# A change to a kernel

A Trainium2 kernel in Tile. Each change is traced through the code before it is run; then its result is given, and at the end why.

## The reference

~~~python
import numpy as np
import jax
import jax.numpy as jnp
def _softmax(x, axis=-1):
    return jax.nn.softmax(x, axis=axis)
def _gelu(x):
    return jax.nn.gelu(x, approximate=True)
def _silu(x):
    return jax.nn.silu(x)
def _sigmoid(x):
    return jax.nn.sigmoid(x)
def _layernorm(x, axis=-1, eps=1e-05):
    m = jnp.mean(x, axis=axis, keepdims=True)
    v = jnp.var(x, axis=axis, keepdims=True)
    return (x - m) / jnp.sqrt(v + eps)
def _scatter_add(tgt, idx, src, axis=0):
    return tgt.at[idx].add(src)
def _segment_sum(src, seg, n):
    return jax.ops.segment_sum(src, seg, n)
kernel_name = 'mk_seq_postln_d1_jaxref_r4_92fd38'
def setup_inputs(seed: int=0):
    np.random.seed(seed)
    _w = jnp.asarray
    def _L0_attn_setup():
        import jax, jax.numpy as jnp
        import numpy as np
        EMBED_DIM = 256
        PROJ_DIM = 64
        key = jax.random.key(seed)
        kx, kq, kk = jax.random.split(key, 3)
        x = jax.random.normal(kx, (8, 1024, EMBED_DIM), dtype=jnp.float32)
        scale = 1.0 / PROJ_DIM ** 0.5
        q_proj = jax.random.normal(kq, (EMBED_DIM, PROJ_DIM), dtype=jnp.float32) * scale
        k_proj = jax.random.normal(kk, (EMBED_DIM, PROJ_DIM), dtype=jnp.float32) * scale
        return {'x': x, 'q_proj': q_proj, 'k_proj': k_proj}
    _L0_attn_in = _L0_attn_setup()
    def _L0_ffn_setup():
        import jax, jax.numpy as jnp
        import numpy as np
        B, S, D, H, E, F, K = (2, 256, 256, 16, 8, 1024, 2)
        EPS = 1e-05
        def _layernorm(x, g, b):
            mu = jnp.mean(x, axis=-1, keepdims=True)
            var = jnp.mean(jnp.square(x - mu), axis=-1, keepdims=True)
            return (x - mu) * jax.lax.rsqrt(var + EPS) * g + b
        key = jax.random.key(seed)
        ks = jax.random.split(key, 12)
        w = lambda k, shape: jax.random.normal(k, shape, dtype=jnp.float32) * 0.02
        return {'x': jax.random.normal(ks[0], (B, S, D), dtype=jnp.float32), 'ln1_g': jnp.ones((D,), jnp.float32), 'ln1_b': jnp.zeros((D,), jnp.float32), 'ln2_g': jnp.ones((D,), jnp.float32), 'ln2_b': jnp.zeros((D,), jnp.float32), 'Wq': w(ks[1], (D, D)), 'Wk': w(ks[2], (D, D)), 'Wv': w(ks[3], (D, D)), 'Wo': w(ks[4], (D, D)), 'Wg': w(ks[5], (D, E)), 'W1': w(ks[6], (E, D, F)), 'b1': jnp.zeros((E, F), jnp.float32), 'W2': w(ks[7], (E, F, D)), 'b2': jnp.zeros((E, D), jnp.float32)}
    _L0_ffn_in = _L0_ffn_setup()
    _d = {'L0_attn_x': _L0_attn_in['x'], 'L0_attn_q_proj': _L0_attn_in['q_proj'], 'L0_attn_k_proj': _L0_attn_in['k_proj'], 'L0_ffn_ln1_g': _L0_ffn_in['ln1_g'], 'L0_ffn_ln1_b': _L0_ffn_in['ln1_b'], 'L0_ffn_ln2_g': _L0_ffn_in['ln2_g'], 'L0_ffn_ln2_b': _L0_ffn_in['ln2_b'], 'L0_ffn_Wq': _L0_ffn_in['Wq'], 'L0_ffn_Wk': _L0_ffn_in['Wk'], 'L0_ffn_Wv': _L0_ffn_in['Wv'], 'L0_ffn_Wo': _L0_ffn_in['Wo'], 'L0_ffn_Wg': _L0_ffn_in['Wg'], 'L0_ffn_W1': _L0_ffn_in['W1'], 'L0_ffn_b1': _L0_ffn_in['b1'], 'L0_ffn_W2': _L0_ffn_in['W2'], 'L0_ffn_b2': _L0_ffn_in['b2']}
    _x0 = _d['L0_attn_x']
    _d['L0_attn_x'] = jax.random.normal(jax.random.fold_in(jax.random.key(seed), 1), (1, 4096, 256), dtype=_x0.dtype)
    del _x0
    return _d
def reference(L0_attn_x, L0_attn_q_proj, L0_attn_k_proj, L0_ffn_ln1_g, L0_ffn_ln1_b, L0_ffn_ln2_g, L0_ffn_ln2_b, L0_ffn_Wq, L0_ffn_Wk, L0_ffn_Wv, L0_ffn_Wo, L0_ffn_Wg, L0_ffn_W1, L0_ffn_b1, L0_ffn_W2, L0_ffn_b2):
    def _L0_attn_ref(x, q_proj, k_proj):
        import jax, jax.numpy as jnp
        import numpy as np
        EMBED_DIM = 256
        PROJ_DIM = 64
        q_prime = jnp.exp(jnp.einsum('bld,de->ble', x, q_proj))
        k_prime = jnp.exp(jnp.einsum('bld,de->ble', x, k_proj))
        kv = jnp.einsum('ble,bld->bed', k_prime, x)
        num = jnp.einsum('ble,bed->bld', q_prime, kv)
        z = 1.0 / (jnp.sum(q_prime, axis=-1, keepdims=True) + 1e-08)
        return num * z
    def _L0_ffn_ref(x, ln1_g, ln1_b, ln2_g, ln2_b, Wq, Wk, Wv, Wo, Wg, W1, b1, W2, b2):
        import jax, jax.numpy as jnp
        import numpy as np
        B, S, D, H, E, F, K = (2, 256, 256, 16, 8, 1024, 2)
        EPS = 1e-05
        def _layernorm(x, g, b):
            mu = jnp.mean(x, axis=-1, keepdims=True)
            var = jnp.mean(jnp.square(x - mu), axis=-1, keepdims=True)
            return (x - mu) * jax.lax.rsqrt(var + EPS) * g + b
        Bb, Ss, Dd = x.shape
        Dh = Dd // H
        h = _layernorm(x, ln1_g, ln1_b)
        q = (h @ Wq).reshape(Bb, Ss, H, Dh)
        k = (h @ Wk).reshape(Bb, Ss, H, Dh)
        v = (h @ Wv).reshape(Bb, Ss, H, Dh)
        scores = jnp.einsum('bqhd,bkhd->bhqk', q, k) / jnp.sqrt(jnp.float32(Dh))
        attn = jax.nn.softmax(scores, axis=-1)
        ctx = jnp.einsum('bhqk,bkhd->bqhd', attn, v).reshape(Bb, Ss, Dd)
        x = x + ctx @ Wo
        m = _layernorm(x, ln2_g, ln2_b)
        xt = m.reshape(-1, Dd)
        T = xt.shape[0]
        probs = jax.nn.softmax(xt @ Wg, axis=-1)
        wts, idx = jax.lax.top_k(probs, K)
        wts = wts / jnp.sum(wts, axis=-1, keepdims=True)
        h1 = jax.nn.gelu(jnp.einsum('td,edf->etf', xt, W1) + b1[:, None, :])
        ye = jnp.einsum('etf,efd->etd', h1, W2) + b2[:, None, :]
        sel = ye[idx, jnp.arange(T)[:, None], :]
        moe_out = jnp.sum(wts[..., None] * sel, axis=1).reshape(Bb, Ss, Dd)
        return x + moe_out
    x = L0_attn_x
    x = _layernorm(x + _L0_attn_ref(x, L0_attn_q_proj, L0_attn_k_proj), axis=-1)
    x = _layernorm(x + _L0_ffn_ref(x, L0_ffn_ln1_g, L0_ffn_ln1_b, L0_ffn_ln2_g, L0_ffn_ln2_b, L0_ffn_Wq, L0_ffn_Wk, L0_ffn_Wv, L0_ffn_Wo, L0_ffn_Wg, L0_ffn_W1, L0_ffn_b1, L0_ffn_W2, L0_ffn_b2), axis=-1)
    return x
_drawn_inputs = setup_inputs
def setup_inputs(seed=0):
    import zlib
    import numpy as np
    out = dict(_drawn_inputs(seed))
    spreads = {'L0_ffn_ln1_g': (1.0, 0.6),
     'L0_ffn_ln1_b': (0.0, 0.8),
     'L0_ffn_ln2_g': (1.0, 0.6),
     'L0_ffn_ln2_b': (0.0, 0.409),
     'L0_ffn_b1': (0.0, 0.618),
     'L0_ffn_b2': (0.0, 0.1)}
    factors = {'L0_ffn_Wq': 8.0, 'L0_ffn_Wk': 8.0}
    for name, (base, spread) in spreads.items():
        noise = np.random.default_rng([zlib.crc32(name.encode()), seed]).standard_normal(out[name].shape)
        drawn = base * np.exp(spread * noise) if base else spread * noise
        out[name] = jnp.asarray(drawn.astype(out[name].dtype))
    for name, factor in factors.items():
        out[name] = (out[name] * factor).astype(out[name].dtype)
    return out
~~~

## The kernel

This version passes the check below. Parts that the changes do not touch are left out, as marked.

~~~python
from collections import deque
from contextlib import ExitStack
import concourse.bass as bass
import concourse.tile as tile
from concourse import mybir
from concourse.bass import ds
from concourse.masks import make_identity
from concourse._compat import with_exitstack
F32 = mybir.dt.float32
F16 = mybir.dt.float16
I32 = mybir.dt.int32
U32 = mybir.dt.uint32
AF = mybir.ActivationFunctionType
ALU = mybir.AluOpType
AX = mybir.AxisListType
PSUM = bass.MemoryType.PSUM
DRAM = bass.MemoryType.DRAM
@with_exitstack
def kernel_body(
    ctx: ExitStack,
    tc: tile.TileContext,
    x: bass.AP,
    q_proj: bass.AP,
    k_proj: bass.AP,
    ln1_g: bass.AP,
    ln1_b: bass.AP,
    ln2_g: bass.AP,
    ln2_b: bass.AP,
    wq: bass.AP,
    wk: bass.AP,
    wv: bass.AP,
    wo: bass.AP,
    wg: bass.AP,
    w1: bass.AP,
    b1: bass.AP,
    w2: bass.AP,
    b2: bass.AP,
    out: bass.AP,
):
    nc = tc.nc
    P = 128
    N, D = x.shape
    NT = N // P
    CH = 512
    NC = N // CH
    TPC = CH // P
    H, DH = 16, 16
    NP = H // 2
    NG = 4
    E = wg.shape[1]
    F = w1.shape[2]
    FT = F // P
    KD = D // P
    LR = q_proj.shape[1]
    EPS = 1e-5
    MS = 32768.0
# ... lines 57 to 62 stand in the diff
    NGRP = NC * NG
    dram = ctx.enter_context(tc.tile_pool(name="dram", bufs=1, space=DRAM))
    cp = ctx.enter_context(tc.tile_pool(name="cp", bufs=1))
    qh_d = dram.tile([2, P, N], F16, name="qh_d")
    ql_d = dram.tile([2, P, N], F16, name="ql_d")
    kh_d = dram.tile([2, P, N], F16, name="kh_d")
    kl_d = dram.tile([2, P, N], F16, name="kl_d")
    x2_d = dram.tile([N, D], F32, name="x2_d")
    list_d = dram.tile([NLIST, 1], I32, name="list_d")
    y_d = dram.tile([2 * N, D], F32, name="y_d")
    w1s_d = dram.tile([E, 2, P, KD, F], F16, name="w1s_d")
    w2s_d = dram.tile([E, 2, P, FT, D], F16, name="w2s_d")
    sc_d = dram.tile([E, P, KD + FT], F32, name="sc_d")
    ident = cp.tile([P, P], F32, name="ident")
    make_identity(nc, ident)
    ident16 = cp.tile([P, P], F16, name="ident16")
    nc.vector.tensor_copy(ident16, ident)
    ones = cp.tile([P, P], F32, name="ones")
    nc.vector.memset(ones, 1.0)
    tri = cp.tile([P, P], F32, name="tri")
    nc.gpsimd.affine_select(
        tri, ones, pattern=[[1, P]], compare_op=ALU.is_gt, fill=0.0, base=0, channel_multiplier=-1
    )
    mhalf = cp.tile([P, 8], F32, name="mhalf")
    nc.vector.memset(mhalf, -0.5)
    iota_i = cp.tile([P, E], I32, name="iota_i")
# ... lines 89 to 94 stand in the diff
    nc.gpsimd.iota(code, pattern=[[2 * P, NT], [1, 2]], base=0, channel_multiplier=2)
    lnp = cp.tile([P, 4, KD], F32, name="lnp")
    wo_sb = cp.tile([P, KD, D], F32, name="wo_sb")
    wg_sb = cp.tile([P, KD, E], F32, name="wg_sb")
    wts = cp.tile([P, NT, 2], F32, name="wts")
    mainst = ExitStack()
    mp = mainst.enter_context(tc.tile_pool(name="mp", bufs=1))
    xs = cp.tile([P, NT, D], F32, name="xs")
    ks = mp.tile([P, NP, N], F16, name="ks")
    vs = mp.tile([P, NT, H * VW + 16], F32, name="vs")
    qsz = [mp.tile([P, 4, CH], F16, name=f"qsz{i}") for i in range(4)]
    for t in qsz:
        nc.gpsimd.memset(t, 0.0)
    nc.gpsimd.memset(vs, 1.0)
    czero = mp.tile([2, CH], F16, name="czero")
    nc.vector.memset(czero, 0.0)
    smp = mainst.enter_context(tc.tile_pool(name="smp", bufs=2))
    ps1st = ExitStack()
    def rstd(dst, var):
        n = var.shape[1]
        nc.vector.tensor_scalar(dst, var, EPS, None, ALU.add)
        nc.gpsimd.tensor_tensor(dst, dst, mhalf[:, :n], ALU.pow)
    def half_exponent(v, up, down):
        nc.vector.tensor_scalar(
            up.bitcast(I32), v.bitcast(I32), 1, 0x3F800000, ALU.logical_shift_right, ALU.bitwise_and
        )
        nc.vector.tensor_scalar(up.bitcast(I32), up.bitcast(I32), 64 << 23, None, ALU.add)
        nc.vector.tensor_scalar(down.bitcast(I32), up.bitcast(I32), -1, 254 << 23, ALU.mult, ALU.add)
    pha = ExitStack()
    wp = pha.enter_context(tc.tile_pool(name="wp", bufs=1))
    ckst = wp.tile([16, CH], F16, name="ckst")
# ... lines 126 to 129 left out
    wq_sb = wp.tile([P, KD, D], F32, name="wq_sb")
    wk_sb = wp.tile([P, KD, D], F32, name="wk_sb")
    wv_sb = wp.tile([P, KD, D], F32, name="wv_sb")
    for t, src in ((qkp[:, :, :LR], q_proj), (qkp[:, :, LR:], k_proj)):
        nc.sync.dma_start(t, src.rearrange("(c p) n -> p c n", p=P))
    for c in range(NC):
        nc.sync.dma_start(
            xs[:, c * TPC : (c + 1) * TPC, :],
            x[c * CH : (c + 1) * CH, :].rearrange("(j p) d -> p j d", p=P),
        )
    for t, src in ((wq_sb, wq), (wk_sb, wk), (wv_sb, wv), (wo_sb, wo), (wg_sb, wg)):
        nc.sync.dma_start(t, src.rearrange("(c p) n -> p c n", p=P))
# ... lines 142 to 154 left out
    with tc.tile_pool(name="a1", bufs=2) as a1, tc.tile_pool(name="a1p", bufs=2, space=PSUM) as a1p:
# ... lines 156 to 180 left out
        for c in range(NC):
# ... lines 182 to 184 left out
            for kt in range(KD):
                pt = a1p.tile([P, CH], F32, name="pt")
# ... lines 187 to 211 left out
    a2 = pha.enter_context(tc.tile_pool(name="a2", bufs=2))
    ps1 = ps1st.enter_context(tc.tile_pool(name="ps1", bufs=3, space=PSUM))
    a2pst = ExitStack()
    a2p = a2pst.enter_context(tc.tile_pool(name="a2p", bufs=1, space=PSUM))
    def load_q(G):
        qc, g = divmod(G, NG)
        dst = qsz[G % 4].rearrange("p (a b) n -> p a b n", b=2)
# ... lines 219 to 231 left out
    def s1_tile(G, hq, kc):
        hl, qt = divmod(hq, TPC)
# ... lines 234 to 236 left out
        s1 = ps1.tile([P, CH], F32, name="s1")
# ... lines 238 to 243 left out
    def front_a(c):
        xc = xs[:, c * TPC : (c + 1) * TPC, :]
        f = fst[c] = {
            "mv": a2.tile([P, 2, TPC, 2], F32, name="mv", bufs=3),
            "rs": a2.tile([P, 2, TPC], F32, name="rs", bufs=3),
            "nb": a2.tile([P, 2, TPC], F32, name="nb", bufs=3),
# ... lines 250 to 274 left out
    def norm(f, i, dst, src):
        rs, nb = f["rs"][:, i, :], f["nb"][:, i, :]
# ... lines 277 to 281 left out
    def front_b(c):
# ... lines 283 to 292 left out
        f["xh"] = a2.tile([P, TPC, D], F32, name="xh")
        norm(f, 1, f["xh"], xc)
        yield
    def front_t(c):
        xh = fst.pop(c)["xh"]
        hT = a2.tile([P, KD, CH], F32, name="hT")
        hTs[c] = hT
        for kt in range(KD):
            pt = a2p.tile([P, CH], F32, name="pp", bufs=3)
# ... lines 302 to 309 left out
        for w, scale, hi_d, lo_d in ((wk_sb, kscale, kh_d, kl_d), (wq_sb, qscale, qh_d, ql_d)):
# ... lines 311 to 354 left out
    with tc.manual_schedule():
# ... lines 356 to 359 left out
        def m_gen(G):
# ... lines 361 to 383 left out
            dst = qsz[G % 4].rearrange("p (a b) n -> p a b n", b=2)
# ... lines 385 to 389 left out
        cur = [0]
        stores = []
# ... lines 392 to 394 left out
        mgens = []
        chain = deque()
        def run_fill():
            for g in list(mgens):
                if next(g, 1):
                    mgens.remove(g)
            while chain and cur[0] % pace[0] == 0:
                if next(chain[0], 1):
                    chain.popleft()
                    continue
                break
# ... lines 406 to 428 left out
        ps2 = att.enter_context(tc.tile_pool(name="ps2", bufs=3, space=PSUM))
# ... lines 430 to 436 left out
        pp = att.enter_context(tc.tile_pool(name="pp", bufs=10))
        cx = att.enter_context(tc.tile_pool(name="cx", bufs=2))
        pts = {}
        ctxs = {}
        def emit_s2(T, j):
# ... lines 442 to 444 left out
            s2 = ps2.tile([P, CH], F32, name="s2")
# ... lines 446 to 452 left out
        def emit_av(T):
# ... lines 454 to 463 left out
            if kt == 31:
                avs = cx.tile([P, CH], F32, name="avs", bufs=1)
                nc.scalar.copy(avs, bank)
                mgens.append(ctx_gen(G, avs))
        def ctx_gen(G, avs):
            qc, g = divmod(G, NG)
            yield
            if g == 0:
                ctxs[qc] = cx.tile([P, TPC, D], F32, name="ctxs")
            bank = misc()
            for qt in range(TPC):
                nc.tensor.transpose(bank[:, qt * P : (qt + 1) * P], avs[:, qt * P : (qt + 1) * P], ident)
            pt = bank.rearrange("p (a c) -> p a c", c=32)
            rc = cx.tile([P, 16], F32, name="rc")
            nc.vector.reciprocal(rc, pt[:, :, DH])
            dst = ctxs[qc][:, :, g * 64 : g * 64 + 64].rearrange("p q (h d) -> p q h d", d=DH)
            for qt in range(TPC):
                nc.vector.tensor_tensor(
                    dst[:, qt], pt[:, 4 * qt : 4 * qt + 4, :DH],
                    rc[:, 4 * qt : 4 * qt + 4].unsqueeze(2).to_broadcast([P, 4, DH]), ALU.mult,
                )
            if g == NG - 1:
                chain.append(chunk_gen(qc))
            yield
        def half_gen(qc, half, ctxt, lg, misc, tags=("ctxT", "x2", "xh2", "mT")):
            t0 = qc * TPC + 2 * half
            bank = misc()
            for j in range(2):
                for kt in range(KD):
                    nc.tensor.transpose(
                        bank[:, (2 * kt + j) * P : (2 * kt + j + 1) * P],
                        ctxt[:, 2 * half + j, kt * P : (kt + 1) * P], ident,
                    )
            ctxT = cx.tile([P, KD, 2 * P], F32, name="ctxT", tag=tags[0], bufs=1)
# ... lines 498 to 501 left out
            for j in range(2):
                for kt in range(KD):
                    nc.tensor.matmul(
                        po[:, j, :], ctxT[:, kt, j * P : (j + 1) * P], wo_sb[:, kt, :],
                        start=(kt == 0), stop=(kt == KD - 1),
                    )
            x2 = cx.tile([P, 2, D], F32, name="x2", tag=tags[1], bufs=1)
            nc.vector.tensor_tensor(x2, po, xs[:, t0 : t0 + 2, :], ALU.add)
            nc.gpsimd.tensor_tensor(xs[:, t0 : t0 + 2, :], xs[:, t0 : t0 + 2, :], x2, ALU.add)
            yield
            bs = cx.tile([P, 2, 6], F32, name="bs2")
            mv = cx.tile([P, 2, 2], F32, name="mv2")
            rs = cx.tile([P, 2], F32, name="rs2")
            for j in range(2):
                nc.vector.bn_stats(bs[:, j, :], x2[:, j, :])
                nc.vector.bn_aggr(mv[:, j, :], bs[:, j, :])
# ... lines 518 to 524 stand in the diff
                )
            nc.sync.dma_start(
                x2_d[t0 * P : (t0 + 2) * P, :].rearrange("(j p) d -> p j d", p=P), xh
            )
            yield
            bank = misc()
            for j in range(2):
                for kt in range(KD):
                    nc.tensor.transpose(
                        bank[:, (2 * kt + j) * P : (2 * kt + j + 1) * P],
                        xh[:, j, kt * P : (kt + 1) * P], ident,
                    )
            mT = cx.tile([P, KD, 2 * P], F32, name="mT", tag=tags[3], bufs=1)
            for kt in range(KD):
                nc.scalar.activation(
                    mT[:, kt, :], bank[:, 2 * kt * P : 2 * (kt + 1) * P], AF.Identity,
                    bias=lnp[:, 3, kt : kt + 1], scale=lnp[:, 2, kt : kt + 1],
                )
            yield
            bank = misc()
            for j in range(2):
                for kt in range(KD):
                    nc.tensor.matmul(
                        bank[:, j * E : (j + 1) * E], mT[:, kt, j * P : (j + 1) * P], wg_sb[:, kt, :],
                        start=(kt == 0), stop=(kt == KD - 1),
                    )
            nc.vector.tensor_copy(
                lg[:, 2 * half : 2 * half + 2, :], bank[:, : 2 * E].rearrange("p (j e) -> p j e", e=E)
            )
            yield
        def chunk_gen(qc):
            ctxt = ctxs.pop(qc)
            lg = cx.tile([P, TPC, E], F32, name="lg")
            if qc < NC - 1:
# ... lines 559 to 565 stand in the diff
                ]
                while pair:
                    pair = [g for g in pair if not next(g, 1)]
                    yield
            s4 = cx.tile([P, TPC], F32, name="s4")
            nc.vector.tensor_reduce(s4, lg, AX.X, ALU.max)
            nc.vector.tensor_tensor(lg, lg, s4.unsqueeze(2).to_broadcast([P, TPC, E]), ALU.subtract)
            pr = cx.tile([P, TPC, E], F32, name="pr")
            nc.scalar.activation(pr, lg, AF.Exp)
            yield
            nc.vector.tensor_reduce(s4, pr, AX.X, ALU.add)
            nc.vector.reciprocal(s4, s4)
            nc.vector.tensor_tensor(pr, pr, s4.unsqueeze(2).to_broadcast([P, TPC, E]), ALU.mult)
            m8 = cx.tile([P, TPC, 8], F32, name="m8")
            i8 = cx.tile([P, TPC, 8], U32, name="i8")
            yield
# ... lines 582 to 585 left out
            nc.vector.tensor_reduce(s4, m8[:, :, 0:2], AX.X, ALU.add)
            nc.vector.reciprocal(s4, s4)
            nc.vector.tensor_tensor(
                wts[:, qc * TPC : (qc + 1) * TPC, :], m8[:, :, 0:2],
                s4.unsqueeze(2).to_broadcast([P, TPC, 2]), ALU.mult,
            )
            yield
            NA = TPC * 2
            fi = cx.tile([P, NA], F32, name="fi")
            nc.vector.tensor_copy(fi.rearrange("p (j k) -> p j k", k=2), i8[:, :, 0:2])
            A = cx.tile([P, NA, E], F32, name="A")
            nc.vector.tensor_tensor(
                A, fi.unsqueeze(2).to_broadcast([P, NA, E]),
                iota8.unsqueeze(1).to_broadcast([P, NA, E]), ALU.is_equal,
            )
            pre = cx.tile([P, NA + 1, E], F32, name="pre")
            nc.gpsimd.memset(pre[:, 0, :], 0.0)
            for a in range(NA):
                nc.gpsimd.tensor_tensor(pre[:, a + 1, :], pre[:, a, :], A[:, a, :], ALU.add)
            yield
            bank = misc()
            W = (NA + 1) * E
# ... lines 608 to 613 left out
            base = cx.tile([P, NA, E], F32, name="base")
            nc.vector.tensor_tensor(
                base, bank[:, : W - E].rearrange("p (a e) -> p a e", e=E),
                off.unsqueeze(1).to_broadcast([P, NA, E]), ALU.add,
            )
            nc.vector.tensor_tensor(off, off, bank[:, W - E : W], ALU.add)
            yield
            nc.vector.tensor_tensor(base, base, A, ALU.mult)
            sl = cx.tile([P, NA], F32, name="sl")
            nc.vector.tensor_reduce(sl, base, AX.X, ALU.add)
            sli = cx.tile([P, NA], I32, name="sli")
            yield
            for j in range(TPC):
                for k in range(2):
                    a = 2 * j + k
                    nc.gpsimd.tensor_copy(sli[:, a : a + 1], sl[:, a : a + 1])
                    ins = nc.gpsimd.indirect_dma_start(
                        out=list_d, out_offset=bass.IndirectOffsetOnAxis(ap=sli[:, a : a + 1], axis=0),
                        in_=code[:, qc * TPC + j, k : k + 1], in_offset=None,
                    )
                    for other in stores:
# ... lines 635 to 640 stand in the diff
                dn = cx.tile([P, KD + FT], F32, name="dn", bufs=1)
                for u in range(4):
                    wf = cx.tile([P, F], F32, name="wf", bufs=1)
                    hi = cx.tile([P, F], F16, name="whi", bufs=1)
                    lo = cx.tile([P, F], F16, name="wlo", bufs=1)
                    sm = cx.tile([P, 4], F32, name="sm", bufs=1)
                    if u < KD:
                        nc.sync.dma_start(wf, w1[e, u * P : (u + 1) * P, :])
                        c0, nsc = u, 1
                    else:
                        f0 = 4 * (u - KD)
                        nc.sync.dma_start(
                            wf.rearrange("p (c d) -> p c d", d=D),
                            w2[e, f0 * P : (f0 + 4) * P, :].rearrange("(c p) d -> p c d", p=P),
                        )
                        c0, nsc = KD + f0, 4
                    W = F // nsc
                    yield
                    yield
                    for i in range(nsc):
                        cs = slice(i * W, (i + 1) * W)
                        nc.scalar.activation(lo[:, cs], wf[:, cs], AF.Abs, accum_out=sm[:, i : i + 1])
                        yield
                    half_exponent(sm[:, :nsc], sc[:, c0 : c0 + nsc], dn[:, c0 : c0 + nsc])
                    yield
                    for i in range(4):
                        k = c0 + (i if nsc == 4 else 0)
                        cs = slice(i * D, (i + 1) * D)
                        nc.scalar.activation(hi[:, cs], wf[:, cs], AF.Copy, scale=dn[:, k : k + 1])
                        yield
                        nc.scalar.activation(wf[:, cs], wf[:, cs], AF.Copy, scale=dn[:, k : k + 1])
                        nc.gpsimd.tensor_tensor(lo[:, cs], wf[:, cs], hi[:, cs], ALU.subtract)
                        yield
                    for part, t in ((0, hi), (1, lo)):
                        if u < KD:
                            nc.sync.dma_start(w1s_d[e, part, :, u, :], t)
                        else:
                            nc.sync.dma_start(
                                w2s_d[e, part, :, f0 : f0 + 4, :], t.rearrange("p (c d) -> p c d", d=D)
                            )
                    yield
# ... lines 682 to 690 stand in the diff
            emit_av(T - 2)
            def s1():
                nonlocal s1i
                if s1i < NS1:
                    emit_s1(s1i)
                    s1i += 1
                    if s1i % 128 == 0:
                        mgens.append(m_gen(s1i // 128 - 1))
            s1()
            if T < NSTEP:
                emit_s2(T, 0)
                emit_s2(T, 1)
            s1()
            s1()
            if T < NSTEP:
                emit_s2(T, 2)
# ... lines 707 to 905 stand in the diff
            yy = fin.tile([P, TPC, 2, D], F32, name="yy", bufs=NC)
            ld = nc.sync.dma_start(
                yy, y_d[2 * c * CH : 2 * (c + 1) * CH, :].rearrange("(j p k) d -> p j k d", p=P, k=2)
            )
            for ins in y_stores:
                tc.add_manual_dep(
                    ld.ins, ins.name,
                    mybir.DependencyInfo(mybir.DependencyClass.Sync, mybir.DependencyReason.DATA),
                    reason="all rows",
                )
            yys.append(yy)
        for c in range(NC):
            yy = yys[c]
            bs = fin.tile([P, TPC, 6], F32, name="bs3")
            mv = fin.tile([P, TPC, 2], F32, name="mv3")
            rs = fin.tile([P, TPC], F32, name="rs3")
            nb = fin.tile([P, TPC], F32, name="nb3")
            xc = xs[:, c * TPC : (c + 1) * TPC, :]
            for j in range(TPC):
                t = c * TPC + j
                nc.scalar.activation(yy[:, j, 0, :], yy[:, j, 0, :], AF.Copy, scale=wts[:, t, 0:1])
            nc.gpsimd.tensor_tensor(xc, xc, yy[:, :, 0, :], ALU.add)
            for j in range(TPC):
                t = c * TPC + j
                nc.vector.scalar_tensor_tensor(
                    xc[:, j, :], yy[:, j, 1, :], wts[:, t, 1:2], xc[:, j, :], ALU.mult, ALU.add
# ... lines 932 to 935 left out
            nc.vector.scalar_tensor_tensor(nb, mv[:, :, 0], -1.0, rs, ALU.mult, ALU.mult)
            o = fin.tile([P, TPC, D], F32, name="o")
            for j in range(TPC):
                nc.scalar.activation(
                    o[:, j, :], xc[:, j, :], AF.Identity, bias=nb[:, j : j + 1], scale=rs[:, j : j + 1]
                )
            nc.sync.dma_start(out[c * CH : (c + 1) * CH, :].rearrange("(j p) d -> p j d", p=P), o)
_OUT_SHAPE = (4096, 256)
def _layouts(inputs):
    import numpy as _np
    a = {k: _np.asarray(v) for k, v in inputs.items()}
    def cols(v):
        return v.reshape(2, 128).T
# ... lines 949 to 970 left out
def kernel(**inputs):
# ... lines 972 to 977 left out
    for name, a in _layouts(inputs).items():
        arrays[f"in_{name}_dram"] = a
        args.append(
            nc.dram_tensor(f"in_{name}_dram", a.shape, _mybir.dt.from_np(a.dtype), kind="ExternalInput").ap()
        )
    args.append(nc.dram_tensor("out_0_dram", _OUT_SHAPE, F32, kind="ExternalOutput").ap())
# ... lines 984 to 987 left out
~~~

## The check

Each version is built for the chip and then run in the instruction-level simulator with its race detector on. The run must end, and the outputs must be finite and agree with the reference within bounds. A version can fail by a data race, a semaphore race, a deadlock, NaN or inf, wrong values, a read of memory that it has not written, or a refusal by the build. The simulator fills memory that was never written with NaN and refuses most reads of bytes that still belong to an earlier tile. Tile gives a tile its slot at its first write; tiles of one tag take their slots in the order in which the code first writes them, while other ready work may be reordered; a deadlock over slots is found when the kernel is built.

## Change 1, to the kernel above

~~~diff
--- before.py
+++ after.py
@@ -57,6 +57,7 @@
     VW = DH + 1
     BLK = 256
     NBLK = 2 * N // BLK + E - 1
+    NEARLY = 6
     NLIST = E * N + BLK
     PAD_CODE = 4 * N - 1
     LEAD = 8
@@ -89,6 +90,10 @@
     nc.gpsimd.iota(iota_i, pattern=[[1, E]], base=0, channel_multiplier=0)
     iota8 = cp.tile([P, E], F32, name="iota8")
     nc.vector.tensor_copy(iota8, iota_i)
+    iotap_i = cp.tile([P, 1], I32, name="iotap_i")
+    nc.gpsimd.iota(iotap_i, pattern=[[1, 1]], base=0, channel_multiplier=1)
+    iotap = cp.tile([P, 1], F32, name="iotap")
+    nc.vector.tensor_copy(iotap, iotap_i)
     off = cp.tile([P, E], F32, name="off")
     nc.vector.tensor_scalar(off, iota8, float(N), None, ALU.mult)
     code = cp.tile([P, NT, 2], I32, name="code")
@@ -518,7 +523,7 @@
                 yield
             rstd(rs, mv[:, :, 1])
             yield
-            xh = cx.tile([P, 2, D], F32, name="xh2", tag=tags[2], bufs=1)
+            xh = cx.tile([P, 2, D], F32, name="xh2", tag=tags[2], bufs=2 if tags[2] == "ctxs" else 1)
             for j in range(2):
                 nc.vector.tensor_scalar(
                     xh[:, j, :], x2[:, j, :], mv[:, j, 0:1], rs[:, j : j + 1], ALU.subtract, ALU.mult
@@ -559,7 +564,7 @@
                 yield from half_gen(qc, 0, ctxt, lg, misc)
                 yield from half_gen(qc, 1, ctxt, lg, misc)
             else:
-                other = ("whi", "wlo", "wf", "avs")
+                other = ("whi", "wlo", "ctxs", "avs")
                 pair = [
                     half_gen(qc, 0, ctxt, lg, lambda: banks[0]),
                     half_gen(qc, 1, ctxt, lg, lambda: banks[1], other),
@@ -635,6 +640,10 @@
                         tc.declare_no_dep(ins.ins, other, reason="distinct slots")
                     stores.append(ins.ins)
                 yield
+            if qc == NC - 2:
+                yield from early_gen()
+            elif qc == NC - 1:
+                yield from table_gen(1)
         def split_gen():
             for e in range(E):
                 sc = cx.tile([P, KD + FT], F32, name="sc", bufs=1)
@@ -682,9 +691,199 @@
                 nc.sync.dma_start(sc_d[e], sc)
                 yield
         bg = split_gen()
-        padt = cx.tile([P, NLIST // P], I32, name="padt", bufs=1)
+        padt = cx.tile([P, NLIST // P], I32, name="padt", tag="mT", bufs=1)
         nc.vector.memset(padt, PAD_CODE)
         nc.sync.dma_start(list_d.rearrange("(p n) o -> p (n o)", p=P), padt)
+        tabs = [cp.tile([P, 2], I32, name=f"tab{i}") for i in range(2)]
+        done = cp.tile([P, E], F32, name="done")
+        def table_gen(late):
+            small = {
+                n: cx.tile([P, E], F32, name="tb_" + n, bufs=1) for n in ("nb", "cum", "ex", "ind", "tmp")
+            }
+            nb, cum, ex, ind, tmp = (small[n] for n in ("nb", "cum", "ex", "ind", "tmp"))
+            ci = cx.tile([P, E], I32, name="tb_ci", bufs=1)
+            row = cx.tile([P, 3], F32, name="tb_row", bufs=1)
+            nc.vector.scalar_tensor_tensor(nb, iota8, -float(N), off, ALU.mult, ALU.add)
+            nc.vector.tensor_scalar(ci, nb, float(BLK - 1) if late else 0.0, None, ALU.add)
+            nc.vector.tensor_scalar(ci, ci, BLK.bit_length() - 1, None, ALU.logical_shift_right)
+            nc.vector.tensor_copy(nb, ci)
+            if late:
+                nc.vector.tensor_tensor(nb, nb, done, ALU.subtract)
+            yield
+            nc.vector.tensor_copy(cum[:, 0:1], nb[:, 0:1])
+            for e in range(1, E):
+                nc.vector.tensor_tensor(cum[:, e : e + 1], cum[:, e - 1 : e], nb[:, e : e + 1], ALU.add)
+                if e % 4 == 3:
+                    yield
+            nc.vector.tensor_tensor(ex, cum, nb, ALU.subtract)
+            nc.vector.tensor_scalar(ind, ex, iotap, None, ALU.is_le)
+            nc.vector.tensor_scalar(tmp, cum, iotap, None, ALU.is_le)
+            nc.vector.tensor_tensor(ind, ind, tmp, ALU.subtract)
+            yield
+            nc.vector.tensor_reduce(row[:, 2:3], ind, AX.X, ALU.add)
+            nc.vector.tensor_tensor(tmp, ind, iota8, ALU.mult)
+            nc.vector.tensor_reduce(row[:, 1:2], tmp, AX.X, ALU.add)
+            if late:
+                nc.vector.tensor_tensor(tmp, done, ex, ALU.subtract)
+                nc.vector.tensor_scalar(tmp, tmp, iotap, float(BLK), ALU.add, ALU.mult)
+            else:
+                nc.vector.tensor_scalar(tmp, ex, -1.0, iotap, ALU.mult, ALU.add)
+                nc.vector.tensor_scalar(tmp, tmp, float(BLK), None, ALU.mult)
+            yield
+            nc.vector.scalar_tensor_tensor(tmp, iota8, float(N), tmp, ALU.mult, ALU.add)
+            nc.vector.tensor_tensor(tmp, tmp, ind, ALU.mult)
+            nc.vector.tensor_reduce(row[:, 0:1], tmp, AX.X, ALU.add)
+            nc.vector.tensor_scalar(row[:, 2:3], row[:, 2:3], -float(E * N), float(E * N), ALU.mult, ALU.add)
+            nc.vector.tensor_tensor(row[:, 0:1], row[:, 0:1], row[:, 2:3], ALU.add)
+            nc.vector.tensor_copy(tabs[late], row[:, 0:2])
+            yield
+            if not late:
+                nc.vector.tensor_scalar(tmp, cum, float(NEARLY), None, ALU.min)
+                nc.vector.tensor_scalar(ex, ex, float(NEARLY), None, ALU.min)
+                nc.vector.tensor_tensor(done, tmp, ex, ALU.subtract)
+                yield
+        vflat = vs.rearrange("p a b -> p (a b)")
+        rings, top = {}, [0]
+        def ring(name, words, bufs):
+            rings[name] = (top[0], words, bufs, [0])
+            top[0] += words * bufs
+        for name, words, bufs in (
+            ("xf", 512, 1), ("xh", 256, 2), ("xl", 256, 2), ("hh", 1024, 2), ("hl", 1024, 2),
+            ("h1", 512, 3), ("yt", 256, 4), ("b2", 256, 3),
+        ):
+            ring(name, words, bufs)
+        assert top[0] <= vflat.shape[1]
+        def room(name, dt):
+            base, words, bufs, n = rings[name]
+            i = base + words * (n[0] % bufs)
+            n[0] += 1
+            v = vflat[:, i : i + words]
+            return v if dt is F32 else v.bitcast(dt)
+        NB = NBLK
+        blk = {}
+        y_stores = []
+        xgs = []
+        def moe_load(b):
+            s = blk[b] = {}
+            late = b >= NEARLY
+            i = b - NEARLY if late else b
+            tab = tabs[late]
+            rrow = nc.sync.value_load(tab[i : i + 1, 0:1], min_val=0, max_val=E * N)
+            re = nc.sync.value_load(tab[i : i + 1, 1:2], min_val=0, max_val=E - 1)
+            es = ds(re, 1)
+            s["lt"] = cx.tile([P, 2], I32, name="lt", bufs=5)
+            ld = nc.sync.dma_start(s["lt"], list_d[ds(rrow, BLK), :].rearrange("(p j) o -> p (j o)", j=2))
+            for ins in stores:
+                tc.add_manual_dep(
+                    ld.ins, ins.name,
+                    mybir.DependencyInfo(mybir.DependencyClass.Sync, mybir.DependencyReason.DATA),
+                    reason="the whole list",
+                )
+            s["sc"] = cx.tile([P, KD + FT], F32, name="sct", bufs=4)
+            nc.sync.dma_start(s["sc"], sc_d[es].rearrange("o p f -> p (o f)"))
+            s["b1"] = cx.tile([P, FT], F32, name="b1t", bufs=4)
+            nc.sync.dma_start(s["b1"], b1[es].rearrange("o p f -> p (o f)"))
+            for k, (n, src) in enumerate((("w1", w1s_d), ("w2", w2s_d))):
+                s[n] = ks[:, 2 * (b % 3) + k, :].rearrange("p (h n) -> p h n", h=2)
+                nc.sync.dma_start(s[n], src[es].rearrange("o h p c f -> p (o h) (c f)"))
+            gi = cx.tile([P, 2], I32, name="gi", bufs=3)
+            nc.vector.tensor_scalar(gi, s["lt"], 1, None, ALU.logical_shift_right)
+            nc.vector.tensor_scalar(gi, gi, N - 1, None, ALU.min)
+            if not xgs:
+                xgs.append(cx.tile([P, 2, 2, D], F32, name="wf", bufs=1))
+            s["xg"] = xgs[0][:, b % 2]
+            for j in range(2):
+                nc.gpsimd.indirect_dma_start(
+                    out=s["xg"][:, j, :], out_offset=None, in_=x2_d,
+                    in_offset=bass.IndirectOffsetOnAxis(ap=gi[:, j : j + 1], axis=0),
+                )
+            s["gb"] = cx.tile([P, 2, KD], F32, name="gb", bufs=3)
+            for i in range(2):
+                nc.vector.tensor_tensor(s["gb"][:, i, :], lnp[:, 2 + i, :], s["sc"][:, :KD], ALU.mult)
+            s["b2d"] = b2[es, :]
+        def moe_x(b):
+            s = blk[b]
+            pt = ps2.tile([P, CH], F32, name="s2")
+            for kt in range(KD):
+                for j in range(2):
+                    nc.tensor.transpose(
+                        pt[:, (2 * kt + j) * P : (2 * kt + j + 1) * P],
+                        s["xg"][:, j, kt * P : (kt + 1) * P], ident,
+                    )
+            xf = room("xf", F32)
+            s["xh"] = room("xh", F16)
+            s["xl"] = room("xl", F16)
+            for kt in range(KD):
+                cs = slice(kt * BLK, (kt + 1) * BLK)
+                for dst in (s["xh"], xf):
+                    nc.scalar.activation(
+                        dst[:, cs], pt[:, cs], AF.Identity,
+                        bias=s["gb"][:, 1, kt : kt + 1], scale=s["gb"][:, 0, kt : kt + 1],
+                    )
+            nc.gpsimd.tensor_tensor(s["xl"], xf, s["xh"], ALU.subtract)
+            s["b2"] = room("b2", F32)
+            nc.sync.dma_start(s["b2"], s["b2d"].to_broadcast([P, D]))
+        def moe_up(b):
+            s = blk[b]
+            w = s["w1"].rearrange("p h (k f) -> p h k f", k=KD)
+            s["hh"] = room("hh", F16).rearrange("p (f n) -> p f n", f=FT)
+            s["hl"] = room("hl", F16).rearrange("p (f n) -> p f n", f=FT)
+            for f2 in range(FT // 2):
+                ph = ps1.tile([P, CH], F32, name="s1").rearrange("p (i n) -> p i n", i=2)
+                h = room("h1", F32).rearrange("p (i n) -> p i n", i=2)
+                for i in range(2):
+                    f = 2 * f2 + i
+                    ops = [(hw, kt, m) for kt in range(KD) for hw, m in ((0, "xh"), (0, "xl"), (1, "xh"))]
+                    for n, (hw, kt, m) in enumerate(ops):
+                        nc.tensor.matmul(
+                            ph[:, i, :], w[:, hw, kt, f * P : (f + 1) * P],
+                            s[m][:, kt * BLK : (kt + 1) * BLK],
+                            start=(n == 0), stop=(n == len(ops) - 1),
+                        )
+                for i in range(2):
+                    f = 2 * f2 + i
+                    nc.scalar.activation(
+                        h[:, i, :], ph[:, i, :], AF.Gelu_apprx_tanh, bias=s["b1"][:, f : f + 1]
+                    )
+                for i in range(2):
+                    f = 2 * f2 + i
+                    sf = s["sc"][:, KD + f : KD + f + 1]
+                    nc.vector.tensor_scalar(s["hh"][:, f, :], h[:, i, :], sf, None, ALU.mult)
+                    nc.vector.scalar_tensor_tensor(
+                        s["hl"][:, f, :], h[:, i, :], sf, s["hh"][:, f, :], ALU.mult, ALU.subtract
+                    )
+                yield
+        def moe_down(b):
+            s = blk.pop(b)
+            w = s["w2"].rearrange("p h (c d) -> p h c d", c=FT)
+            for j in range(2):
+                py = ps2.tile([P, CH], F32, name="s2")[:, :D]
+                ops = [(hw, f, m) for f in range(FT) for hw, m in ((0, "hh"), (1, "hh"), (0, "hl"))]
+                for n, (hw, f, m) in enumerate(ops):
+                    nc.tensor.matmul(
+                        py, s[m][:, f, j * P : (j + 1) * P], w[:, hw, f, :],
+                        start=(n == 0), stop=(n == len(ops) - 1),
+                    )
+                    if n == 11:
+                        yield
+                yt = room("yt", F32)
+                nc.vector.tensor_tensor(yt, py, s["b2"], ALU.add)
+                si = cx.tile([P, 1], I32, name="si", bufs=4)
+                nc.gpsimd.tensor_copy(si, s["lt"][:, j : j + 1])
+                ins = nc.gpsimd.indirect_dma_start(
+                    out=y_d, out_offset=bass.IndirectOffsetOnAxis(ap=si, axis=0),
+                    in_=yt, in_offset=None, bounds_check=2 * N - 1, oob_is_err=False,
+                )
+                for other in y_stores:
+                    tc.declare_no_dep(ins.ins, other, reason="distinct rows")
+                y_stores.append(ins.ins)
+                yield
+        def early_gen():
+            yield from table_gen(0)
+            moe_load(0)
+            yield
+            moe_load(1)
+            yield
         NSTEP = NGRP * 32
         for T in range(NSTEP + 2):
             cur[0] = T
@@ -707,199 +906,31 @@
                 emit_s2(T, 3)
             s1()
             run_fill()
-            if T >= 32 and T % 2 == 0:
+            if T >= 32 and T % 3:
                 next(bg, None)
             if T % 32 == 8 and T // 32 + 2 < NGRP:
                 load_q(T // 32 + 2)
+        assert not chain and next(bg, 1)
         pace[0] = 1
-        while mgens or chain:
-            cur[0] += 1
-            run_fill()
+        moe_x(0)
+        for b in range(NB + 1):
+            if b + 2 == NEARLY:
+                while mgens or chain:
+                    run_fill()
+            if 2 <= b + 2 < NB:
+                moe_load(b + 2)
+            up = moe_up(b) if b < NB else iter(())
+            down = moe_down(b - 1) if b >= 1 else iter(())
+            for n in range(5):
+                next(up, None)
+                run_fill()
+                next(down, None)
+                if n == 2 and b + 1 < NB:
+                    moe_x(b + 1)
+                run_fill()
     att.close()
     ps1st.close()
     mainst.close()
-    NDB = NBLK - E
-    eb = cp.tile([1, 2, NDB], I32, name="eb")
-    moe = ExitStack()
-    mo = moe.enter_context(tc.tile_pool(name="mo", bufs=2))
-    with tc.tile_pool(name="pl", bufs=1) as pl:
-        cnt = pl.tile([1, E], F32, name="cnt")
-        nc.vector.scalar_tensor_tensor(cnt, iota8[0:1, :], -float(N), off[0:1, :], ALU.mult, ALU.add)
-        ci = pl.tile([1, E], I32, name="ci")
-        nc.vector.tensor_scalar(ci, cnt, float(BLK - 1), None, ALU.add)
-        nc.vector.tensor_scalar(ci, ci, BLK.bit_length() - 1, None, ALU.logical_shift_right)
-        nb = pl.tile([1, E], F32, name="nb")
-        nc.vector.tensor_scalar(nb, ci, 1.0, 1.0, ALU.max, ALU.subtract)
-        cum = pl.tile([1, E], F32, name="cum")
-        nc.vector.tensor_copy(cum[:, 0:1], nb[:, 0:1])
-        for e in range(1, E):
-            nc.vector.tensor_tensor(cum[:, e : e + 1], cum[:, e - 1 : e], nb[:, e : e + 1], ALU.add)
-        bi_i = pl.tile([1, NDB], I32, name="bi_i")
-        nc.gpsimd.iota(bi_i, pattern=[[1, NDB]], base=0, channel_multiplier=0)
-        bi = pl.tile([1, NDB], F32, name="bi")
-        nc.vector.tensor_copy(bi, bi_i)
-        le = pl.tile([1, NDB, E], F32, name="le")
-        sh = [1, NDB, E]
-        nc.vector.tensor_tensor(
-            le, cum.unsqueeze(1).to_broadcast(sh), bi.unsqueeze(2).to_broadcast(sh), ALU.is_le
-        )
-        ef = pl.tile([1, NDB], F32, name="ef")
-        nc.vector.tensor_reduce(ef, le, AX.X, ALU.add)
-        nc.vector.tensor_tensor(le, le, nb.unsqueeze(1).to_broadcast(sh), ALU.mult)
-        ex = pl.tile([1, NDB], F32, name="ex")
-        nc.vector.tensor_reduce(ex, le, AX.X, ALU.add)
-        nc.vector.tensor_tensor(ex, bi, ex, ALU.subtract)
-        nc.vector.tensor_scalar(ex, ex, 1.0, float(BLK), ALU.add, ALU.mult)
-        dm = pl.tile([1, NDB], F32, name="dm")
-        nc.vector.tensor_scalar(dm, ef, float(E) - 0.5, None, ALU.is_lt)
-        nc.vector.tensor_tensor(ex, ex, dm, ALU.mult)
-        row = pl.tile([1, NDB], F32, name="row")
-        nc.vector.scalar_tensor_tensor(row, ef, float(N), ex, ALU.mult, ALU.add)
-        nc.vector.tensor_copy(eb[:, 0, :], row)
-        nc.vector.tensor_scalar(ef, ef, float(E - 1), None, ALU.min)
-        nc.vector.tensor_copy(eb[:, 1, :], ef)
-    with (
-        tc.tile_pool(name="mop", bufs=2, space=PSUM) as mop,
-        tc.manual_schedule(),
-    ):
-        blk = {}
-        def moe_rows(b):
-            s = blk.setdefault(b, {})
-            if b < E:
-                s["rows"], es = slice(b * N, b * N + BLK), slice(b, b + 1)
-            else:
-                i = b - E
-                rrow = nc.sync.value_load(eb[0:1, 0, i : i + 1], min_val=0, max_val=E * N)
-                re = nc.sync.value_load(eb[0:1, 1, i : i + 1], min_val=0, max_val=E - 1)
-                s["rows"], es = ds(rrow, BLK), ds(re, 1)
-            s["es"] = es
-            s["lt"] = mo.tile([P, 2], I32, name="lt", bufs=5)
-            ld = nc.sync.dma_start(s["lt"], list_d[s["rows"], :].rearrange("(p j) o -> p (j o)", j=2))
-            for ins in stores:
-                tc.add_manual_dep(
-                    ld.ins, ins.name,
-                    mybir.DependencyInfo(mybir.DependencyClass.Sync, mybir.DependencyReason.DATA),
-                    reason="the whole list",
-                )
-            s["sc"] = mo.tile([P, KD + FT], F32, name="sct", bufs=4)
-            nc.sync.dma_start(s["sc"], sc_d[es].rearrange("o p f -> p (o f)"))
-            s["b1"] = mo.tile([P, FT], F32, name="b1t", bufs=4)
-            nc.sync.dma_start(s["b1"], b1[es].rearrange("o p f -> p (o f)"))
-            s["b2"] = mo.tile([P, D], F32, name="b2t", bufs=4)
-            nc.sync.dma_start(s["b2"], b2[es, :].to_broadcast([P, D]))
-        def moe_weights(b):
-            s = blk.setdefault(b, {})
-            es = slice(b, b + 1) if b < E else s["es"]
-            for n, src in (("w1", w1s_d), ("w2", w2s_d)):
-                s[n] = mo.tile([P, 2, 2048], F16, name=n + "t", bufs=3)
-                nc.sync.dma_start(s[n], src[es].rearrange("o h p c f -> p (o h) (c f)"))
-        def moe_gather(b):
-            s = blk[b]
-            gi = mo.tile([P, 2], I32, name="gi", bufs=3)
-            nc.vector.tensor_scalar(gi, s["lt"], 1, None, ALU.logical_shift_right)
-            nc.vector.tensor_scalar(gi, gi, N - 1, None, ALU.min)
-            s["xg"] = mo.tile([P, 2, D], F32, name="xg", bufs=3)
-            for j in range(2):
-                nc.gpsimd.indirect_dma_start(
-                    out=s["xg"][:, j, :], out_offset=None, in_=x2_d,
-                    in_offset=bass.IndirectOffsetOnAxis(ap=gi[:, j : j + 1], axis=0),
-                )
-            s["gb"] = mo.tile([P, 2, KD], F32, name="gb", bufs=3)
-            for i in range(2):
-                nc.vector.tensor_tensor(s["gb"][:, i, :], lnp[:, 2 + i, :], s["sc"][:, :KD], ALU.mult)
-        def moe_x(b):
-            s = blk[b]
-            pt = mop.tile([P, KD, BLK], F32, name="ptm", bufs=2)
-            for kt in range(KD):
-                for j in range(2):
-                    nc.tensor.transpose(
-                        pt[:, kt, j * P : (j + 1) * P], s["xg"][:, j, kt * P : (kt + 1) * P], ident
-                    )
-            xf = mo.tile([P, KD, BLK], F32, name="xf")
-            s["xh"] = mo.tile([P, KD, BLK], F16, name="xhi")
-            s["xl"] = mo.tile([P, KD, BLK], F16, name="xlo")
-            for kt in range(KD):
-                for dst in (s["xh"], xf):
-                    nc.scalar.activation(
-                        dst[:, kt, :], pt[:, kt, :], AF.Identity,
-                        bias=s["gb"][:, 1, kt : kt + 1], scale=s["gb"][:, 0, kt : kt + 1],
-                    )
-            nc.gpsimd.tensor_tensor(s["xl"], xf, s["xh"], ALU.subtract)
-        def moe_up(b):
-            s = blk[b]
-            w = s["w1"].rearrange("p h (k f) -> p h k f", k=KD)
-            s["hh"] = mo.tile([P, FT, BLK], F16, name="hhi")
-            s["hl"] = mo.tile([P, FT, BLK], F16, name="hlo")
-            for f2 in range(FT // 2):
-                ph = mop.tile([P, 2, BLK], F32, name="ph", bufs=3)
-                h = mo.tile([P, 2, BLK], F32, name="h1", bufs=3)
-                for i in range(2):
-                    f = 2 * f2 + i
-                    ops = [(hw, kt, m) for kt in range(KD) for hw, m in ((0, "xh"), (0, "xl"), (1, "xh"))]
-                    for n, (hw, kt, m) in enumerate(ops):
-                        nc.tensor.matmul(
-                            ph[:, i, :], w[:, hw, kt, f * P : (f + 1) * P], s[m][:, kt, :],
-                            start=(n == 0), stop=(n == len(ops) - 1),
-                        )
-                for i in range(2):
-                    f = 2 * f2 + i
-                    nc.scalar.activation(
-                        h[:, i, :], ph[:, i, :], AF.Gelu_apprx_tanh, bias=s["b1"][:, f : f + 1]
-                    )
-                for i in range(2):
-                    f = 2 * f2 + i
-                    sf = s["sc"][:, KD + f : KD + f + 1]
-                    nc.vector.tensor_scalar(s["hh"][:, f, :], h[:, i, :], sf, None, ALU.mult)
-                    nc.vector.scalar_tensor_tensor(
-                        s["hl"][:, f, :], h[:, i, :], sf, s["hh"][:, f, :], ALU.mult, ALU.subtract
-                    )
-                yield
-        def moe_down(b):
-            s = blk.pop(b)
-            w = s["w2"].rearrange("p h (c d) -> p h c d", c=FT)
-            for j in range(2):
-                py = mop.tile([P, D], F32, name="py", bufs=3)
-                ops = [(hw, f, m) for f in range(FT) for hw, m in ((0, "hh"), (1, "hh"), (0, "hl"))]
-                for n, (hw, f, m) in enumerate(ops):
-                    nc.tensor.matmul(
-                        py, s[m][:, f, j * P : (j + 1) * P], w[:, hw, f, :],
-                        start=(n == 0), stop=(n == len(ops) - 1),
-                    )
-                    if n == 11:
-                        yield
-                yt = mo.tile([P, D], F32, name="yt", bufs=4)
-                nc.vector.tensor_tensor(yt, py, s["b2"], ALU.add)
-                si = mo.tile([P, 1], I32, name="si", bufs=4)
-                nc.gpsimd.tensor_copy(si, s["lt"][:, j : j + 1])
-                ins = nc.gpsimd.indirect_dma_start(
-                    out=y_d, out_offset=bass.IndirectOffsetOnAxis(ap=si, axis=0),
-                    in_=yt, in_offset=None, bounds_check=2 * N - 1, oob_is_err=False,
-                )
-                for other in y_stores:
-                    tc.declare_no_dep(ins.ins, other, reason="distinct rows")
-                y_stores.append(ins.ins)
-                yield
-        y_stores = []
-        moe_weights(0)
-        moe_weights(1)
-        moe_rows(0)
-        moe_rows(1)
-        moe_gather(0)
-        moe_gather(1)
-        moe_x(0)
-        for b in range(NBLK + 1):
-            if b + 2 < NBLK:
-                moe_rows(b + 2)
-                moe_weights(b + 2)
-                moe_gather(b + 2)
-            up = moe_up(b) if b < NBLK else iter(())
-            down = moe_down(b - 1) if b >= 1 else iter(())
-            for n in range(5):
-                next(up, None)
-                if n == 1 and b + 1 < NBLK:
-                    moe_x(b + 1)
-                next(down, None)
-    moe.close()
     with tc.tile_pool(name="fin", bufs=3) as fin:
         yys = []
         for c in range(NC):
~~~

### Trace

1. Hunks in order.
- `NEARLY = 6`: blocks 0 to 5 use an early table.
- New `iotap_i`, `iotap` [128,1] in `cp`: the partition index.
- `xh` in `half_gen`: `bufs=2` when its tag is "ctxs".
- The last chunk's second half takes tag "ctxs" for `xh` in place of "wf".
- `chunk_gen` ends with `early_gen()` at qc=6 and `table_gen(1)` at qc=7.
- `padt` moves to tag "mT". New `tabs`, `done`, `table_gen`. MoE buffers become rings in `vs`, weights go into `ks`, gathers into a "wf" tile, PSUM comes from `ps2` "s2" and `ps1` "s1".
- `bg` advances on `T % 3`; new `assert not chain and next(bg, 1)`; the MoE loop moves inside the attention scope; pools `mo`, `mop`, `pl` go.

2. Constants. N=4096, NC=8, NGRP=32, NSTEP=1024, NBLK=32+7=39, NLIST=33024. `padt` is 258 words, 1032 B per partition, under the 2048 B of `mT`. It is written and read before the first `mT`, so the single slot frees.

3. When does `early_gen` run? The assert demands `chain` be empty after T=1025. `emit_av(T - 2)` appends `ctx_gen(G)` at kt=31, so at T=32G+33. For qc=6, g=3: G=27, T=897; `chain.append(chunk_gen(6))` follows at about T=898. For G=31 the append is at T=1025; that step's `run_fill` stops at the first `yield` of `ctx_gen`, so chunk 7 is not yet in `chain`. Hence a passing assert means chunk 6, including `early_gen`, finished inside the T loop, while groups 28 to 31 are still being emitted.

4. Can the assert hold? Yields of chunk 6: `half_gen` has 8 visible (1, 2 in the bn loop, 1, 1, 1, 1, plus any in lines 498 to 501), about 16 to 18 for two halves; then 5 or 6, 8 scatter yields, `table_gen(0)` 1+2+1+1+1+1=7, and 2 loads. Total about 41. About 127 steps remain. With `pace[0]` of 1 to 3 this fits (41×3=123); the starting value of `pace` is in the omitted lines. `bg`: per u<KD, 2+1+1+8+1=13 yields; per u≥KD, 16; per expert 58+1=59; total 472. Calls: T from 32 to 1025, two of three, about 662. It is exhausted at about T=32+708=740, before `early_gen`, so `w1s_d`, `sc_d` are written first and the "wf" slot is free.

5. What does `moe_load` write? `s[n] = ks[:, 2 * (b % 3) + k, :]`, then `nc.sync.dma_start(s[n], src[es]...)`. For b=0: `ks[:,0]`, `ks[:,1]`. For b=1: `ks[:,2]`, `ks[:,3]`. Each slice is 4096 fp16, equal to 2×2048. `ks` is [P, NP=8, N]: head pair p holds heads 2p and 2p+1. Group g covers four heads (`g * 64`, DH=16), so pairs 2g and 2g+1. Is a key still needed when overwritten? Chunk 7 groups: G=28 (g=0, pairs 0,1) has s2 at T=896 to 927; G=29 (g=1, pairs 2,3) at T=928 to 959; G=30 at 960 to 991. The s1 pass runs ahead (four per step, 128 per group), so s2 is the last reader of `ks`.

6. Timing of those writes, starting near T=899. `moe_load(0)` comes after about 39 advances, `moe_load(1)` after 40. At pace 1: T≈938 and 939. Pairs 0,1 are finished at 927, but pairs 2,3 would be overwritten during G=29, and later s2 steps would read expert weights as keys. At pace 2: T≈977 and 979, after 959, safe. At pace 3: T≈1016 to 1022, safe and just inside the assert. The line `pace[0] = 1` after the loop and the test `cur[0] % pace[0] == 0` show a pace that is changed to 1 there; its earlier value is not printed. Tile orders the DMA after earlier reads of the same bytes. With a pace of 2 or more the suspicion closes. `moe_load(2)` writes pairs 4,5 only after the T loop.

7. `vs` rings. Words: 512+512+512+2048+2048+1536+1024+768=8960; `vs` has 32×(272+16)=9216, so the assert holds. The first ring write is `moe_x(0)`, after the last `emit_av(1023)` at T=1025. `ctx_gen(31)` reads `avs`, not `vs`. Ring reuse in program order: `xh` bufs 2, `moe_x(b+1)` at n=2 of trip b overwrites block b−1's, read in trip b−1. `hh` bufs 2: up(b) writes b%2 while down(b−1) reads the other. `b2` bufs 3 is ample. All are slices of one tile, ordered by Tile's tracking.

8. `ks` ring in the loop. Trip b issues `moe_load(b+2)` at its start, slot (b+2)%3 = (b−1)%3. `moe_down(b-1)` is emitted later in the same trip and reads `s["w2"]` = `ks[:, 2*((b-1)%3)+1]`. By hand: trip 1 calls `moe_load(3)`, which writes `ks[:,0]` and `ks[:,1]` with block 3's weights. Then `down = moe_down(0)` reads `blk[0]["w2"]` = `ks[:,1]`. In the old code these were pool tiles with `bufs=3`, so the load of block 3 waited for the release of block 0's tile. Now they are slices of one tile, and program order is write, then read: Tile makes down(0) wait for the load of block 3. `moe_down` is a generator whose matmuls are traced at `next(down, None)`, after the load. So block b−1 multiplies `hh` (scaled by its own expert's `sc`) with W2 of block b+2. Trip 20: load(22) slot 1, down(19) slot 1. Trip 36: load(38) slot 2, down(35) slot 2. With about four blocks per expert, b−1 and b+2 mostly belong to different experts; even block 0 against 3 differs when expert 0 has three full blocks by chunk 6 (about 896 entries on average). The result is finite wrong rows in `y_d`. W2 halves are scaled fp16 of similar size and the accumulation is fp32, so no overflow follows.

9. `xg`: `xgs[0][:, b % 2]`. `moe_load(b+2)` at trip b overwrites block b's gather, read by `moe_x(b)` in trip b−1 (or before the loop for b=0). Sound. The tile is [P,2,2,256] fp32, 4 KiB, as `wf`.

10. Tables. Early: floor(count/256) full blocks; `done` clips to six. Late: ceil minus `done`, row offset (done−ex+p)·256. Late blocks needed ≤ 39−6=33 if six early ones are real; about 7168 entries give at least 21 full blocks. Unused rows point at E·N, padded with `PAD_CODE`, dropped by `bounds_check`. Early loads read 256 rows already scattered and carry dependencies on `stores`; chunk 7's scatters into `list_d` follow the loads of blocks 0 and 1 in program order. `value_load` reads `tab[i]` at partition i up to 32; the Trainium skill does not say whether this is restricted. `tabs[1]` is written in the drain at b=4, before `moe_load(6)`.

11. Slots. "ctxs" bufs 2: chunk 6's tile is released, chunk 7's is live, `xh` takes the other slot. `lt` lives from load(b) to down(b), trips b−2 to b+1, four live of five. `sct` and `b1t` are last read in up(b). "s1" and "s2" tiles are each consumed before three more are written. Added SBUF is small; the total cannot be formed. Gathers from `x2_d` before chunk 7 is stored use rows of chunks 0 to 6 only.

12. Ranking. The overwrite of W2 in step 8 is certain on every schedule and is ordered, so no race is raised; it yields finite wrong expert outputs for most tokens, small beside the residual but systematic. A build refusal (assert, `value_load` partition, space) is possible but rests on unseen lines. Forecast: wrong values.

Verdict before the run: it gives wrong values (chance of passing: 6 in 100).

### Result

The version gave wrong values.

~~~text
output 0 (1, 4096, 256): relative error 1.195e-01 (under 2e-2 is asked for); farthest at (0, 3516, 68): 1.5560905933380127 for 0.7481170296669006
~~~

## Trying a fix

Step 8 found it: W2 is replaced before `moe_down(b-1)` reads it, giving finite rows with relative error 1.195e-01. Position 3516 lies in chunk 6, so chunk 7's keys need not be involved. The repair can keep four blocks' weights apart, and `ks` has NP=8 slices for them.

~~~diff
--- before.py
+++ after.py
@@ -785,5 +785,5 @@
             nc.sync.dma_start(s["b1"], b1[es].rearrange("o p f -> p (o f)"))
             for k, (n, src) in enumerate((("w1", w1s_d), ("w2", w2s_d))):
-                s[n] = ks[:, 2 * (b % 3) + k, :].rearrange("p (h n) -> p h n", h=2)
+                s[n] = ks[:, 2 * (b % 4) + k, :].rearrange("p (h n) -> p h n", h=2)
                 nc.sync.dma_start(s[n], src[es].rearrange("o h p c f -> p (o h) (c f)"))
             gi = cx.tile([P, 2], I32, name="gi", bufs=3)
~~~

In trip b, blocks b-1, b, b+1 and b+2 now occupy four distinct slots, and the largest slice index is 7, inside `ks`, so no space is added. Block 3 takes slices 6 and 7 only after the T loop, when the keys are finished. Blocks 0 and 1 keep their slices, so the early load of block 1 during chunk 7 stays the main risk: it rests on the starting pace, which is not printed. Chance of passing: 88 in 100.

The patched version passed the check.

The pass confirms that step 8's overwrite was the fault, and the patch cures it (the patched version was not run on a chip). It gives up no part of the change and takes no new space. Another place to mend is the order: the weight loads of block b+2 issued after `moe_down(b - 1)` is traced would also do (not run). The pass also settles the risk named for block 1's early load under this check.

## Why change 1 failed

The rule, from the code: slices of the one tile `ks` take effect in program order, and no slot release protects a block's weights. Before the change `mo.tile(..., bufs=3)` gave each block its own tile, whose slot was reused only after release, so the same loop order was sound. W1 escapes: `moe_up(b - 1)` finishes in trip b−1. The accesses are ordered, so a chip would compute the same wrong rows (not run).

The trace in hindsight. Step 8 decided it; the slots of trips 1, 20 and 36 recount correctly.

Step 4 is false in counts. "8 visible" yields in `half_gen`: seven are printed (1+2+1+1+1+1). "8 scatter yields" is false: that `yield` stands in the `for j in range(TPC)` loop, outside the loop over `k`, so there are four. The printed yields add up to 14+6+4+7+2=33. The left-out lines 498 to 501 and 582 to 585 may add more, so "about 41" is not shown. Step 6 inherits the count: by the printed yields alone, `moe_load(0)` runs on advance 32, after 14+6+4+7=31 yields.

Step 10's "written in the drain at b=4" is likely false: trips 0 to 3 call `run_fill` 40 times, and chunk 7 shows about 24 yields, so `tabs[1]` is likely written sooner. The drain only sets the latest point.

Steps 4 and 6 rested on the unprinted starting `pace`. Both doubts are settled: the build ran, so the assert, the space and `value_load` were accepted; the patched version passes and still writes pairs 0 to 3 for blocks 0 and 1, so it shows no key overwritten early.

To carry over. When pool tiles with `bufs` are replaced by hand-indexed slices of one tile, run the loop and check that each slot's last read, including reads traced late inside a generator, comes before the next load with the same modulus.
